# A change to a kernel

A Trainium2 kernel in raw Bass. Each change is traced through the code before it is run; then its result is given, and at the end why.

## The inputs

From the reference program:

~~~python
kernel_name = 'mk_vit_tower_d2_tok_img256_r4_cf2a62'
~~~

The reference program's inputs, by name, type and shape:

~~~text
x: float32 [4, 64, 64, 64]
L0_tok_qkv_w: float32 [192, 64]
L0_tok_qkv_b: float32 [192]
L0_tok_proj_w: float32 [64, 64]
L0_tok_proj_b: float32 [64]
L0_attn_W_qkv: float32 [192, 64]
L0_attn_W_proj: float32 [64, 64]
L0_attn_b_proj: float32 [64]
L0_attn_temperature: float32 [1]
L0_ffn_route_id: int32 [64]
L0_ffn_Wi: float32 [128, 64]
L0_ffn_bi: float32 [128]
L0_ffn_Wr: float32 [2, 16, 128, 128]
L0_ffn_br: float32 [2, 16, 128]
L0_ffn_Ws: float32 [2, 1, 128, 128]
L0_ffn_bs: float32 [2, 1, 128]
L0_ffn_Wo: float32 [64, 128]
L0_ffn_bo: float32 [64]
L1_attn_Wqkv: float32 [64, 192]
L1_attn_bqkv: float32 [192]
L1_ffn_weight: float32 [1, 8, 64, 64]
L1_ffn_proj_w: float32 [8, 64]
L1_ffn_proj_b: float32 [8]
L1_ffn_scale: float32 [1, 1, 64]
~~~

## The kernel

This version passes the check below. Parts that the changes do not touch are left out, as marked.

~~~python
from contextlib import ExitStack
import numpy as np
import concourse.bass as bass
from concourse import mybir
F32 = mybir.dt.float32
BF16 = mybir.dt.bfloat16
I32 = mybir.dt.int32
ALU = mybir.AluOpType
ACT = mybir.ActivationFunctionType
AX = mybir.AxisListType
P = 128
B, H, W, C = 4, 64, 64, 64
NH, HD = 8, 8
TOK = B * H * W
TILES = TOK // P
WIN = 8
QP = 4
NQ = QP * QP
HALF = 3
# ... lines 20 to 26 stand in the diff
TINY = 2.0 ** -126
HID, NEXP, NLAY = 128, 16, 2
NG = 8
EPS = 1e-5
ALPHA = 0.99
STRIPS = H // QP
# ... lines 33 to 38 stand in the diff
    ch = np.arange(C)
    half = HD // 2
    freq = (1.0 / 10000.0 ** (np.arange(0, half, 2, dtype=np.float32) / half)).astype(np.float32)
    _, use, d = head_rows()
    f = freq[(d % half) // 2]
# ... lines 44 to 54 left out
    row = np.arange(P)
    t["q_mask"] = ((row % C // HD)[:, None] == np.arange(NH)[None, :]).astype(np.float32)
    t["ones_h"] = np.broadcast_to(np.arange(4)[:, None] == np.arange(32)[None, :] // HD, (P, 4, 32)).astype(np.float32)
    keys = np.zeros((2, C, 8, KS, KS), np.float32)
    for x in range(2):
        for n in range(8):
            keys[x, HOT[x] + n, n] = 1
# ... lines 62 to 74 stand in the diff
    mask[:, 32 + KS:32 + 2 * KS] = np.where(far, BIG, 0.0)[:, None, None, :]
    for x in range(2):
        mask[x, EDGE[x]] = BIG
    mask = mask.reshape(P, P)
# ... lines 79 to 94 left out
def build(nc, a, out):
    ctx = ExitStack()
    with ctx:
        def sb(name, shape, dt=F32):
            return ctx.enter_context(nc.sbuf_tensor(name, shape, dt))
        def sem(name):
            return ctx.enter_context(nc.semaphore(name))
        bank = {n: ctx.enter_context(nc.psum_tensor("ps_" + n, [P, 512], F32)) for n in ("T", "J1", "AV", "OT")}
# ... lines 103 to 106 left out
        ident = sb("ident", [P, P])
# ... lines 108 to 115 left out
        w_kq2, w_v2, w_p2, bias2 = sb("w_kq2", [P, P]), sb("w_v2", [P, C]), sb("w_p2", [P, 4, C]), sb("bias2", [P, C])
        temp = sb("temp", [P, 1])
# ... lines 118 to 124 left out
        spread_f, spread = sb("spread_f", [P, 4 * P]), sb("spread", [P, 4 * P], BF16)
        lane_sum_f, lane_sum = sb("lane_sum_f", [P, 32]), sb("lane_sum", [P, 2, 32], BF16)
# ... lines 127 to 133 stand in the diff
        prob1, rec1, aT1 = sb("prob1", [P, 4, 512]), sb("rec1", [P, 256]), sb("aT1", [P, 512])
# ... lines 135 to 151 stand in the diff
        hidT = sb("hidT", [P, 3, 256])
        w_exp = sb("w_exp", [P, NLAY, HID + 1])
# ... lines 154 to 156 left out
        gates, xg = sb("gates", [P, 256]), sb("xg", [P, 1024], BF16)
        sgn = prob1[:, :, :].bitcast(BF16)
# ... lines 159 to 168 stand in the diff
        s_w = sem("weights_loaded")
        s_later = sem("later_weights_loaded")
# ... lines 171 to 182 left out
        def times(count, most=None):
            if isinstance(count, int):
                return max(min(count, most) if most else count, 0) + 1
            return count + 1
        s_settled = sem("settled")
        def settle(eng):
            eng.sem_inc(s_settled, 1)
        T1 = named("tok", "x_in", "xT_ps", "xT_sb", "qk_ps", "rope_mul", "rope", "k_ps", "k_sb", "v_ps", "v_sb", "max_ps", "max_done", "top_ps", "top_sb",
                   "scores", "exp_done", "av_done", "rec_done", "attn_out", "proj", "h_done")
        T2 = named("loc", "q_in", "k_in", "edge_in0", "edge_in1", "v_in0", "v_in1", "q_block", "k_patch", "max_ps", "max_done", "maxT", "negmax",
                   "scores", "exp_done", "av_done", "rec_done", "attn_out", "proj", "h_done")
        L = named("pre", "stats", "mv", "veps", "rstd", "xn", "xT_ps", "xT_sb", "kq_ps", "v_ps", "k_sb", "q_sb", "v_sb", "stored0", "stored1",
                  "padded", "biased")
# ... lines 196 to 208 left out
        def rows_of(x):
            return slice(C * x, C * (x + 1))
# ... lines 211 to 226 left out
            return ring(k - 1 if k < 6 else k, par)
        def strips_ahead(eng, front, strip):
# ... lines 229 to 239 stand in the diff
            with eng.Fori(1, NT // 2 - end) as j:
                part(j, 0)
                part(j, 1)
            for j in range(NT // 2 - end, NT // 2):
                part(j, 0)
                part(j, 1)
        def after(j, par):
            return (j, 1) if par == 0 else (j + 1, 0)
        def before(j, par):
            return (j, 0) if par == 1 else (j - 1, 1)
        NT = TOK // 512
        NS = TOK // 256
        block = ctx.enter_context(nc.Block())
        @block.sync
        def _(sp):
# ... lines 255 to 267 left out
            def x_in(i):
                sp.wait_ge(T1["xT_ps"], times(i))
                sp.dma_start(xin[:, :, :], x_v[:, bass.ds(i * 4, 4), :]).then_inc(T1["x_in"], 16)
# ... lines 271 to 273 left out
            for dst, src in loads:
                sp.dma_start(dst, src).then_inc(s_w, 16)
            for n, (dst, src) in enumerate(later):
                sp.dma_start(dst, src).then_inc(s_later, 16)
                if n % 8 == 7 and n < 24:
                    x_in(n // 8 + 1)
            with sp.Fori(4, NT) as i:
# ... lines 281 to 338 stand in the diff
                sp.wait_ge(FF["hid_sb"], times(i * 3))
                settle(sp)
                e = sp.value_load(route_x[0:1, bass.ds(i, 1)], min_val=0, max_val=NEXP)
                sp.dma_start(w_exp[:, :, :], experts[:, :, bass.ds(e, 1), :].rearrange("p l a n -> p l (a n)")).then_inc(FF["w_in"], 16)
            def store(i):
                sp.wait_ge(BN["y"], times(i + 1))
                settle(sp)
                sp.dma_start(o_v[:, bass.ds(i * 2, 2), :], yo[:, :, :]).then_inc(BN["stored"], 16)
# ... lines 347 to 365 left out
        def _(gp):
# ... lines 367 to 372 left out
            for stage in (T2, L):
                for signal in stage.values():
                    gp.sem_inc(signal, 1)
            for n, (dst, value) in enumerate(fills):
                if n:
                    gp.wait_ge(s_const, n)
                gp.memset(dst, value).then_inc(s_const, 1)
            gp.wait_ge(s_const, NCONST)
            gp.wait_ge(s_later, 16 * NLATER)
            gp.tensor_tensor(shared[:, :, 0:HID], shared[:, :, 0:HID],
                             ident[:, :].rearrange("p (a n) -> p a n", a=1).broadcast_to((P, NLAY, P)), ALU.add).then_inc(s_shared, 1)
            gp.wait_ge(s_shared, 1)
            for l in range(NLAY):
                if l:
                    gp.wait_ge(s_prep, l)
# ... lines 388 to 407 stand in the diff
                settle(gp)
                gp.tensor_tensor(q_block[:, par, :].rearrange("c (p h q) -> c p h q", h=NH, q=NQ),
                                 q_st[:, :].rearrange("c (p a q) -> c p a q", a=1, q=NQ).broadcast_to((P, 8, NH, NQ)),
                                 q_mask[:, :].rearrange("c (a h e) -> c a h e", a=1, e=1).broadcast_to((P, 8, NH, NQ)),
# ... lines 412 to 421 stand in the diff
            gp.memset(tile_b[PARTS:P, :, :], 0.0).then_inc(s_clear, 1)
            gp.wait_ge(s_clear, 2)
            def strips(j, par):
# ... lines 425 to 427 left out
                if e is not None:
                    inv_std("ffn", FF, e)
                    gp.wait_ge(FF["xn"], times((e + 1) * 2))
                    settle(gp)
                    gp.tensor_tensor(h[:, bass.ds(e * 2, 2), :], h[:, bass.ds(e * 2, 2), :],
                                     b_o[:, :].rearrange("p (a c) -> p a c", a=1).broadcast_to((P, 2, C)), ALU.add).then_inc(FF["biased"], 1)
# ... lines 434 to 437 left out
        def _(pe):
            def turn(src, width, n, q, k):
                settle(pe)
                for t in range(n):
                    mm = pe.transpose(bank["T"][0:width, t * P:(t + 1) * P], src(t), ident[:, :])
                mm.then_inc(q[k], 1)
            pe.sem_inc(T2["scores"], CREDIT)
            pe.sem_inc(T2["av_done"], CREDIT)
# ... lines 446 to 493 left out
            def tok_scores(i, par):
                pe.wait_ge(T1["top_sb"], times(i + 1))
                settle(pe)
                for g in range(2):
                    for p in range(4):
                        for e in range(2):
                            at = slice((p * 2 + e) * NKT, (p * 2 + e + 1) * NKT)
# ... lines 501 to 511 left out
            def tok_values(i, par):
# ... lines 513 to 520 left out
                for p in range(4):
                    for e in range(2):
                        for j in range(4):
                            at = slice((p * 2 + e) * NKT, (p * 2 + e + 1) * NKT)
# ... lines 525 to 527 left out
            def tok_project(i):
# ... lines 529 to 531 left out
                for y in range(4):
                    for y2 in range(2):
                        for ab in range(2):
                            at = 32 * (2 * y2 + ab)
# ... lines 536 to 538 left out
            def tok(j, par):
                i = j * 2 + par
                last = isinstance(i, int)
# ... lines 542 to 562 left out
            pairs(pe, tok)
# ... lines 564 to 594 stand in the diff
                n = 4 * NKL
                for x in range(2):
                    pe.matmul(m_loc[x][:, 0:n], top_half(q_rows[rows_of(x), :]), top_half(key_rows[rows_of(x), par, g * n:(g + 1) * n]), start=True, stop=False)
                for u in range(4):
                    for x in range(2):
                        at = 4 * g + u
# ... lines 601 to 607 stand in the diff
            def scores(j, par, g):
# ... lines 609 to 613 left out
                for u in range(4):
                    for x in range(2):
                        at = 4 * g + u
                        pe.matmul(s_loc[x][0:NKL, u * P:(u + 1) * P], top_half(key_rows[rows_of(x), par, at * NKL:(at + 1) * NKL]), mT[rows_of(x), par, :],
                                  start=True, stop=False)
                    for x in range(2):
                        at = 4 * g + u
                        mm = pe.matmul(s_loc[x][0:NKL, u * P:(u + 1) * P], key_patch[rows_of(x), par, at * NKL:(at + 1) * NKL],
                                       q_block[rows_of(x), par, at * P:(at + 1) * P], start=False, stop=True)
                mm.then_inc(T2["scores"], 1)
# ... lines 624 to 631 stand in the diff
                attn = bank["AV"][:, :].rearrange("m (a r p c) -> m p a r c", a=4, r=QP, c=QP)
                for hd in range(4):
                    for x in range(2):
                        for e in range(2):
                            m = slice(32 * (2 * x + e), 32 * (2 * x + e + 1))
                            at = prob1[0:NKL, 2 * g + x, :].rearrange("k (p h r c) -> k h p r c", p=4, h=NH, r=QP)[:, 4 * e + hd, :, :, :]
                            pe.matmul(sums[m, 4 * g:4 * g + 4, :, :], ones_h[0:NKL, hd, :], at, start=hd == 0, stop=hd == 3)
                for u in range(4):
                    for x in range(2):
                        for e in range(2):
                            m = slice(32 * (2 * x + e), 32 * (2 * x + e + 1))
# ... lines 643 to 649 stand in the diff
                for t in range(2):
                    for a4 in range(4):
                        for r in (2 * t, 2 * t + 1):
                            for x in range(2):
                                at = C * (r % 2) + 32 * x
                                mm = pe.matmul(bank["J1"][at:at + 32, t * C:(t + 1) * C], aT1[rows_of(x), a4 * P + 32 * r:a4 * P + 32 * (r + 1)],
# ... lines 656 to 681 stand in the diff
                turns = min(max(j, 0), NSTRIP + 3) if isinstance(j, int) else j
                def weights(k, half, d):
                    settle(pe)
                    for oh in range(2):
                        for a in range(2):
                            at = (2 * (k % 2) + a) * 4 + k // 2
                            mm = pe.matmul(d[:, a * 512 + oh * 256:a * 512 + (oh + 1) * 256], w_parts[:, at, oh, :, :].rearrange("r i o -> r (i o)"),
                                           x_parts[half][:, at * 256:(at + 1) * 256], start=True, stop=True)
                    mm.then_inc(BN["w_ps"], 1)
# ... lines 691 to 840 left out
        def _(act):
# ... lines 842 to 852 left out
            def tok_v(i, par):
                act.wait_ge(T1["v_ps"], times(i + 1))
                act.wait_ge(T1["av_done"], times(i - 1))
                for ab in range(2):
                    for e in range(2):
                        m = slice(C * ab, C * (ab + 1))
                        at = HD * (2 * e + ab)
                        act.activation(v_tok[par][m, :, 4 * e:4 * e + 4, at:at + HD],
                                       bank["T"][m, 0:256].rearrange("k (p h d) -> k p h d", p=4, d=HD)[:, :, 4 * e:4 * e + 4, :], ACT.Copy).then_inc(T1["v_sb"], 1)
            def tok(j, par):
                i = j * 2 + par
                last = isinstance(i, int)
                act.wait_ge(T1["top_ps"], times(i + 1))
                act.activation(top1_T[:, :], s_tok[3][:, 0:P], ACT.Copy, scale=-1.0).then_inc(T1["top_sb"], 1)
                act.wait_ge(T1["av_done"], times(i))
                for n in range(4):
                    act.wait_ge(T1["scores"], times(i * 2 + n // 2 + 1))
# ... lines 870 to 878 left out
            tok_turned(1)
# ... lines 880 to 913 stand in the diff
            def strips(j, par):
# ... lines 915 to 921 left out
                if p is not None:
                    act.wait_ge(BN["y_part"], times(p * 4 + 4))
                    act.wait_ge(BN["y_ps"], times(p))
                    act.activation(ysum[:, :], bank["AV"][:, 0:256], ACT.Copy).then_inc(BN["ysum"], 1)
                if f is not None or g is not None:
                    act.wait_ge(FF["xT_ps"], times(j))
                    act.activation(xfgT[:, :], bank["T"][:, 0:256], ACT.Copy).then_inc(FF["xT_sb"], 1)
# ... lines 929 to 956 left out
        def _(dve):
            def moments(name, q, i, src):
                stats, mv, veps, _ = ln_sb[name]
                n = stats.shape[1]
                for t in range(n):
                    dve.bn_stats(stats[:, t, :], src(t)).then_inc(q["stats"], 1)
                for t in range(n):
                    dve.wait_ge(q["stats"], times(i * n + t + 1))
                    settle(dve)
                    dve.bn_aggr(mv[:, t, :], stats[:, t, :]).then_inc(q["mv"], 1)
                dve.wait_ge(q["mv"], times((i + 1) * n))
                dve.tensor_scalar(veps[:, :], mv[:, :, 1], EPS, None, ALU.add).then_inc(q["veps"], 1)
            def normalize(name, q, i, src, dst, turned, count):
                _, mv, _, rstd = ln_sb[name]
                dve.wait_ge(q["rstd"], times(i + 1))
                dve.wait_ge(turned, times(count))
                for t in range(mv.shape[1]):
                    s = src(t)
                    d = dst(t)
                    if len(d.shape) == 3:
                        s = s.rearrange("p (a c) -> p a c", a=1).broadcast_to((P, 2, C))
                    dve.tensor_scalar(d, s, mv[:, t, 0:1], rstd[:, t:t + 1], ALU.subtract, ALU.mult).then_inc(q["xn"], 1)
            def rows(t0, n):
                return h[:, bass.ds(t0, n), :]
            def row(t0):
                return lambda t: h[:, bass.ds(t0 + t, 1), :].rearrange("p a c -> p (a c)")
# ... lines 983 to 1001 left out
                dve.tensor_tensor(t_cos[:, :], bank["T"][:, :], cos[:, :], ALU.mult).then_inc(T1["rope_mul"], 1)
                dve.tensor_tensor(t_sin[:, :], bank["J1"][:, :], sin[:, :], ALU.mult).then_inc(T1["rope_mul"], 1)
# ... lines 1004 to 1009 left out
                dve.tensor_tensor(rows(i * 4, 4), bank["OT"][:, 0:256].rearrange("p (t c) -> p t c", t=4),
                                  bias1[:, :].rearrange("p (a c) -> p a c", a=1).broadcast_to((P, 4, C)), ALU.add).then_inc(T1["h_done"], 1)
# ... lines 1012 to 1024 left out
            def tok(j, par):
                i = j * 2 + par
                last = isinstance(i, int)
# ... lines 1028 to 1035 left out
            tok_max(0)
            tok_rope(1, 1)
# ... lines 1038 to 1063 stand in the diff
                for x in range(2):
                    dve.tensor_reduce(m_sb[:, C * x + HOT[x] + 4 * g:C * x + HOT[x] + 4 * g + 4], m_loc[x][:, 0:4 * NKL].rearrange("p (u n) -> p u n", u=4),
                                      AX.X, ALU.max).then_inc(T2["max_done"], 1)
            def weigh(i):
                dve.wait_ge(T2["av_done"], credited((i + 1) * 2))
                dve.reciprocal(rec2[:, :], bank["OT"][:, 0:P]).then_inc(T2["rec_done"], 1)
                dve.wait_ge(T2["rec_done"], times(i + 1))
                dve.wait_ge(T2["proj"], times(i))
# ... lines 1072 to 1090 stand in the diff
            dve.wait_ge(T2["h_done"], times(NS))
            def add_rows(i, ps, q):
                dve.tensor_tensor(rows(i * 2, 2), bank[ps][:, 0:128].rearrange("p (t c) -> p t c", t=2), rows(i * 2, 2), ALU.add).then_inc(q["h_done"], 1)
            def gate_weights(j):
                if j == 0:
                    dve.tensor_copy(spread[:, :], spread_f[:, :]).then_inc(s_placed, 1)
                    dve.tensor_copy(lane_sum[:, 0, :], lane_sum_f[:, :]).then_inc(s_placed, 1)
                    dve.tensor_scalar(lane_sum[:, 1, :], lane_sum_f[:, :], 1.0 / TINY, None, ALU.mult).then_inc(s_placed, 1)
# ... lines 1099 to 1102 left out
                    dve.tensor_copy(w_high, w_bin).then_inc(s_placed, 1)
                    dve.wait_ge(s_placed, 4)
                    dve.tensor_tensor(w_rest, w_bin, w_high, ALU.subtract).then_inc(s_placed, 1)
# ... lines 1106 to 1135 left out
                    dve.tensor_scalar(gates[:, :], bank["T"][:, 0:256], b_gate[:, 0:1], 0.0, ALU.add, ALU.is_gt).then_inc(BN["gates"], 1)
                if b is not None:
                    dve.wait_ge(RT["out_ps"], times(b + 1))
                    dve.tensor_tensor(rows(b * 2, 2), bank["OT"][:, 256:384].rearrange("p (t c) -> p t c", t=2), rows(b * 2, 2), ALU.add).then_inc(RT["h_done"], 1)
# ... lines 1140 to 1150 left out
                    dve.tensor_tensor(ud3[:, :], bank["OT"][:, 0:256], decay_q[:, :], ALU.mult).then_inc(RT["ud"], 1)
# ... lines 1152 to 1154 left out
                    dve.tensor_tensor(ys[:, :, :], bank["T"][:, 256:256 + 2 * C].rearrange("p (t c) -> p t c", t=2),
                                      scale_bc[:, :].rearrange("p (a c) -> p a c", a=1).broadcast_to((P, 2, C)), ALU.mult).then_inc(BN["ys"], 1)
# ... lines 1157 to 1171 left out
                    dve.tensor_tensor(sd3[:, :, :], bank["OT"][:, 0:256].rearrange("p (t n) -> p t n", t=2),
                                      decay[:, :].rearrange("p (a n) -> p a n", a=1).broadcast_to((P, 2, P)), ALU.mult).then_inc(RT["sd"], 1)
# ... lines 1174 to 1181 left out
                    dve.tensor_tensor(rows(f * 2, 2), bank["J1"][:, 0:128].rearrange("p (t c) -> p t c", t=2), rows(f * 2, 2), ALU.add).then_inc(FF["h_done"], 1)
# ... lines 1183 to 1189 left out
NSTRIP = TOK // 256
# ... lines 1191 to 1193 left out
def kernel(x, L0_tok_qkv_w, L0_tok_qkv_b, L0_tok_proj_w, L0_tok_proj_b, L0_attn_W_qkv, L0_attn_W_proj, L0_attn_b_proj,
# ... lines 1195 to 1203 left out
    order = C * (use // 2) + (4 * (use % 2) + j) * HD + d
# ... lines 1205 to 1243 left out
~~~

## The check

Each version is built for the chip and then run in the instruction-level simulator with its race detector on. The run must end, and the outputs must be finite and agree with the reference within bounds. A version can fail by a data race, a semaphore race, a deadlock, NaN or inf, wrong values, a read of memory that it has not written, or a refusal by the build. The simulator fills memory that was never written with NaN and refuses most reads of bytes that still belong to an earlier tile.

## Change 1, to the kernel above

~~~diff
--- before.py
+++ after.py
@@ -20,7 +20,10 @@
 KS = QP + 2 * HALF
 NKL = KS * KS
 NKT = WIN * WIN
-PW = W + 2 * HALF
+PR = H + 2 * HALF
+NC = W // QP + 2
+ROW = QP * NC
+LEAD = 5
 EDGE = (C - 1, 0)
 HOT = (0, 1)
 BIG = 1.0e9
@@ -33,6 +36,11 @@
 def head_rows():
     r = np.arange(P)
     return r // 32, r % 32 // HD, r % HD
+def key_order():
+    order = []
+    for b, steps in ((1, (0, 1, 2)), (2, (0, 1, 2)), (0, (1, 2)), (3, (0, 1))):
+        order += [r * KS + QP * step + b - 1 for r in range(KS) for step in steps]
+    return order
 def shape_tables():
     t = {}
     t["ident"] = np.eye(P, dtype=np.float32)
@@ -62,13 +70,14 @@
     for k in range(KS):
         keys[:, 32 + k, :, k, :] = 1
         keys[:, 32 + KS + k, :, :, k] = 1
-    t["key_rows"] = keys.reshape(P, 8 * NKL)
+    order = key_order()
+    t["key_rows"] = keys.reshape(P, 8, NKL)[:, :, order].reshape(P, 8 * NKL)
     edge = np.zeros((STRIPS, 2, 8, KS, KS), np.float32)
     edge[:, 0, 0, :, :HALF] = 1
     edge[:, 1, 7, :, KS - HALF:] = 1
     edge[0, :, :, :HALF, :] = 1
     edge[STRIPS - 1, :, :, KS - HALF:, :] = 1
-    t["edge"] = edge.reshape(STRIPS, 2, 8 * NKL)
+    t["edge"] = edge.reshape(STRIPS, 2, 8, NKL)[:, :, :, order].reshape(STRIPS, 2, 8 * NKL)
     far = np.abs(np.arange(KS)[:, None] - HALF - np.arange(QP)[None, :]) > HALF
     mask = np.zeros((2, C, NH, QP, QP), np.float32)
     mask[:, 32:32 + KS] = np.where(far, BIG, 0.0)[:, None, :, None]
@@ -127,7 +136,7 @@
         half_sum_f, half_sum, scale_bc = sb("half_sum_f", [P, C]), sb("half_sum", [P, C], BF16), sb("scale_bc", [P, C])
         route_i, route_f, route_ok, route_x = sb("route_i", [1, 64], I32), sb("route_f", [1, 64]), sb("route_ok", [1, 64]), sb("route_x", [1, 64], I32)
         minus_half = sb("minus_half", [P, 4])
-        zeros = sb("zeros", [C, HALF * PW])
+        zeros = sb("zeros", [C, 4 * C])
         xin = sb("xin", [P, 4, C])
         xT = sb("xT", [P, 512])
         t_cos, t_sin, rot = sb("t_cos", [P, 512]), sb("t_sin", [P, 512]), sb("rot", [P, 2, 512])
@@ -135,17 +144,17 @@
         top1, top1_T = sb("top1", [P, 4, 32]), sb("top1_T", [P, P], BF16)
         tile_a, tile_b = sb("tile_a", [P, 2, 1024]), sb("tile_b", [P, 2, 1024])
         q_block, v_patch = tile_a, tile_b[0:NKL, :, :].rearrange("k a (p c) -> k a p c", c=C)
-        key_st, key_patch, key_rows = sb("key_st", [P, KS * PW]), sb("key_patch", [P, 2, 8 * NKL]), sb("key_rows", [P, 2, 8 * NKL])
+        key_st, key_patch, key_rows = sb("key_st", [P, KS * ROW]), sb("key_patch", [P, 2, 8 * NKL]), sb("key_rows", [P, 2, 8 * NKL])
         q_st = sb("q_st", [P, P])
         m_sb, mT = sb("m_sb", [P, P]), sb("mT", [P, 2, P], BF16)
         rec2 = sb("rec2", [P, P])
         rstd_warm = sb("table_warm", [P, 1])
-        xn = sb("xn", [P, 4, C])
-        xnp = sb("xnp", [P, 2, 512])
-        kpad, q_sb, v_sb = sb("kpad", [C, 2, WIN * PW]), sb("q_sb", [P, 2, 512]), sb("v_sb", [P, 2, 4, C])
+        xn = sb("xn", [P, 2, C])
+        xnp = sb("xnp", [P, 2, 256])
+        kpad, q_sb, v_sb = sb("kpad", [C, 2, QP * ROW]), sb("q_sb", [P, 2, 256]), sb("v_sb", [P, 2, 2, C])
         xfgT, xrT = sb("xfgT", [P, 256]), sb("xrT", [P, 256])
         ln_sb = {}
-        for n, t in (("pre", 4), ("ffn", 2), ("ret", 2), ("bin", 2)):
+        for n, t in (("pre", 2), ("ffn", 2), ("ret", 2), ("bin", 2)):
             ln_sb[n] = (sb("stats_" + n, [P, t, 6]), sb("mv_" + n, [P, t, 2]), sb("veps_" + n, [P, t]), sb("rstd_" + n, [P, t]))
         xn_fg, xn_r = sb("xn_fg", [P, 2, P]), sb("xn_r", [P, 2, P])
         keep = sb("keep", [P, 2, NSTRIP])
@@ -159,10 +168,10 @@
         x_parts = [tile_a[:, :, :].rearrange("p a n -> p (a n)").bitcast(BF16), tile_b[:, :, :].rearrange("p a n -> p (a n)").bitcast(BF16)]
         PARTS = 96
         w_bin, w_rest = key_patch[0:PARTS, :, :].rearrange("p a n -> p (a n)")[:, 0:1024], key_rows[0:PARTS, :, :].rearrange("p a n -> p (a n)")[:, 0:1024]
-        w_high, w_mid, w_sel = rot[0:PARTS, 0, :].bitcast(BF16), rot[0:PARTS, 1, :].bitcast(BF16), q_sb[0:PARTS, 0, :].bitcast(BF16)
+        w_high, w_mid, w_sel = rot[0:PARTS, 0, :].bitcast(BF16), rot[0:PARTS, 1, :].bitcast(BF16), q_sb[0:PARTS, :, :].rearrange("p a n -> p (a n)").bitcast(BF16)
         ysum, ys, yo = sb("ysum", [P, 256], BF16), sb("ys", [P, 2, C]), sb("yo", [P, 2, C])
-        k_d = nc.dram_tensor("k_d", (B, C, PW * PW), F32, kind="Internal").ap()
-        v_d = nc.dram_tensor("v_d", (B, PW * PW, C), F32, kind="Internal").ap()
+        k_d = nc.dram_tensor("k_d", (B, C, PR * ROW), F32, kind="Internal").ap()
+        v_d = nc.dram_tensor("v_d", (B, PR * ROW, C), F32, kind="Internal").ap()
         q_d = nc.dram_tensor("q_d", (NSTRIP, P, P), F32, kind="Internal").ap()
         x_v = a["x"].rearrange("b (t y) w c -> (y w) (b t) c", y=2)
         o_v = out.rearrange("b (t p) c -> p (b t) c", p=P)
@@ -229,11 +238,20 @@
             front()
             strip(0, 0)
             strip(0, 1)
-            with eng.Fori(1, NSTRIP // 2 - 1) as j:
+            full = (NSTRIP - LEAD - 1) // 2
+            with eng.Fori(1, full) as j:
                 strip(j, 0)
                 strip(j, 1)
-            strip(NSTRIP // 2 - 1, 0)
-            strip(NSTRIP // 2 - 1, 1)
+            for j in range(full, NSTRIP // 2):
+                strip(j, 0)
+                strip(j, 1)
+        def ahead(j, par):
+            i = j * 2 + par
+            m = i + LEAD
+            return m if not isinstance(i, int) or m < NSTRIP else None
+        def made(j, par):
+            i = j * 2 + par
+            return min(i + LEAD + 1, NSTRIP) if isinstance(i, int) else i + LEAD + 1
         def pairs(eng, part, end=1):
             part(0, 0)
             part(0, 1)
@@ -281,58 +299,83 @@
                 x_in(i)
             sp.wait_ge(s_const, NCONST)
             for b in range(B):
-                for at in (0, (PW - HALF) * PW):
-                    sp.dma_start(k_d[b, :, at:at + HALF * PW], zeros[:, :]).then_inc(L["padded"], 16)
-                    sp.dma_start(v_d[b, at:at + HALF * PW, :].rearrange("n c -> (n c)").rearrange("(p n) -> p n", p=C), zeros[:, :]).then_inc(L["padded"], 16)
-                inner = v_d[b, HALF * PW:(PW - HALF) * PW, :].rearrange("(r w) c -> r w c", w=PW)
-                for at in (0, PW - HALF):
-                    sp.dma_start(inner[:, at:at + HALF, :], zeros[:, 0:HALF * C].rearrange("r (w c) -> r w c", c=C)).then_inc(L["padded"], 16)
-            def store_rows(b, w, par):
-                i = b * WIN + w
-                sp.wait_ge(L["k_sb"], times(i + 1))
+                for at in (0, (PR - HALF) * ROW):
+                    sp.dma_start(k_d[b, :, at:at + HALF * ROW], zeros[:, 0:HALF * ROW]).then_inc(L["padded"], 16)
+                    sp.dma_start(v_d[b, at:at + HALF * ROW, :].rearrange("n c -> (n c)").rearrange("(p n) -> p n", p=C), zeros[:, 0:HALF * ROW]).then_inc(L["padded"], 16)
+                inner = v_d[b, HALF * ROW:(PR - HALF) * ROW, :].rearrange("(p g n) c -> p g n c", g=QP, n=NC)
+                for at in (0, NC - 1):
+                    sp.dma_start(inner[:, :, at, :], zeros[:, :].rearrange("p (g c) -> p g c", c=C)).then_inc(L["padded"], 16)
+            def store_rows(b, s, m, par):
+                sp.wait_ge(L["k_sb"], times(m + 1))
                 settle(sp)
-                sp.dma_start(k_d[bass.ds(b, 1), :, bass.ds((w * WIN + HALF) * PW, WIN * PW)].rearrange("a c n -> (a c) n"),
+                sp.dma_start(k_d[bass.ds(b, 1), :, bass.ds((s * QP + HALF) * ROW, QP * ROW)].rearrange("a c n -> (a c) n"),
                              kpad[:, par, :]).then_inc(L["stored%d" % par], 16)
-                sp.wait_ge(L["q_sb"], times((i + 1) * 2))
+                sp.wait_ge(L["q_sb"], times(m + 1))
                 settle(sp)
-                sp.dma_start(q_d[bass.ds(i * 2, 2), :, :].rearrange("t (x c) n -> c (t x) n", c=C),
+                sp.dma_start(q_d[bass.ds(m, 1), :, :].rearrange("t (x c) n -> c (t x) n", c=C),
                              q_sb[C:P, par, :].rearrange("c (a n) -> c a n", n=P)).then_inc(L["stored%d" % par], 16)
-                sp.wait_ge(L["v_sb"], times(i + 1))
+                sp.wait_ge(L["v_sb"], times(m + 1))
                 settle(sp)
-                for y in range(2):
-                    dst = v_d[bass.ds(b, 1), bass.ds((w * WIN + HALF + y) * PW, 7 * PW), :].rearrange("a n c -> (a n) c")
-                    sp.dma_start(bass.AP(dst.tensor, dst.offset + HALF * C, [[C, W], [2 * PW * C, 4], [1, C]]),
-                                 v_sb[C * y:C * (y + 1), par, :, :]).then_inc(L["stored%d" % par], 16)
-            with sp.Fori(0, B) as b:
-                with sp.Fori(0, WIN // 2) as half:
-                    store_rows(b, half * 2, 0)
-                    store_rows(b, half * 2 + 1, 1)
-            for par in range(2):
-                sp.wait_ge(L["stored%d" % par], times(32 * NT))
-            sp.wait_ge(L["padded"], times(16 * 6 * B))
-            sp.wait_ge(T1["av_done"], times(NT))
-            def strip_in(b, s, par):
-                i = b * STRIPS + s
-                sp.wait_ge(T2["k_patch"], times(i))
+                for t in range(2):
+                    dst = v_d[bass.ds(b, 1), bass.ds((s * QP + HALF + 2 * t) * ROW, 2 * ROW), :].rearrange("a n c -> (a n) c")
+                    sp.dma_start(bass.AP(dst.tensor, dst.offset + C, [[NC * C, 2 * QP], [C, W // QP], [1, C]]),
+                                 v_sb[:, par, t, :]).then_inc(L["stored%d" % par], 16)
+            def stored(pair, par):
+                sp.wait_ge(L["stored%d" % par], times((pair + 1) * 64))
+            def keys_in(b, s, i):
+                sp.wait_ge(T2["k_patch"], times(i * 2))
                 settle(sp)
                 for x in range(2):
-                    n = KS * PW - 32 * x
-                    sp.dma_start(key_st[rows_of(x), 0:n], k_d[bass.ds(b, 1), :, bass.ds(s * (QP * PW) + 32 * x, n)].rearrange("a c n -> (a c) n")).then_inc(T2["k_in"], 16)
+                    n = KS * ROW - 8 * x
+                    sp.dma_start(key_st[rows_of(x), 0:n], k_d[bass.ds(b, 1), :, bass.ds(s * (QP * ROW) + 8 * x, n)].rearrange("a c n -> (a c) n")).then_inc(T2["k_in"], 16)
                 sp.wait_ge(T2["q_block"], times(i))
                 settle(sp)
                 sp.dma_start(q_st[:, :], q_d[bass.ds(i, 1), :, :].rearrange("a r n -> (a r) n")).then_inc(T2["q_in"], 16)
+            def edge_in(s, i, par):
                 sp.wait_ge(T2["scores"], credited((i - 1) * 2))
                 settle(sp)
                 sp.dma_start(key_rows[EDGE[0]:C + EDGE[1] + 1, par, :], a["edge"][bass.ds(s, 1), :, :].rearrange("a x n -> (a x) n")).then_inc(T2["edge_in%d" % par], 16)
+            def values_in(b, s, i, par):
                 sp.wait_ge(T2["av_done"], credited((i - 1) * 2))
                 settle(sp)
-                for r in range(KS):
-                    src = v_d[bass.ds(b, 1), bass.ds((s * QP + r) * PW, PW), :].rearrange("a n c -> (a n) c")
-                    sp.dma_start(v_patch[r * KS:(r + 1) * KS, par, :, :], bass.AP(src.tensor, src.offset, [[C, KS], [QP * C, 16], [1, C]])).then_inc(T2["v_in%d" % par], 16)
-            with sp.Fori(0, B) as b:
-                with sp.Fori(0, STRIPS // 2) as pair:
-                    strip_in(b, pair * 2, 0)
-                    strip_in(b, pair * 2 + 1, 1)
+                at = 0
+                for column, first, steps in ((1, 0, 3), (2, 0, 3), (0, 1, 2), (3, 0, 2)):
+                    src = v_d[bass.ds(b, 1), bass.ds(s * (QP * ROW) + column * NC + first, NC), :].rearrange("a n c -> (a n) c")
+                    sp.dma_start(v_patch[at:at + KS * steps, par, :, :].rearrange("k a c -> k (a c)"),
+                                 bass.AP(src.tensor, src.offset, [[ROW * C, KS], [C, steps], [1, (W // QP) * C]])).then_inc(T2["v_in%d" % par], 16)
+                    at += KS * steps
+            def strip_io(b, s, pair, par):
+                i = b * STRIPS + s
+                whole = isinstance(s, int)
+                last = whole and isinstance(b, int) and b == B - 1
+                edge_in(s, i, par)
+                if not last or s + 1 < STRIPS:
+                    over = whole and s + 1 == STRIPS
+                    if not last or s + 2 < STRIPS:
+                        stored(b * (STRIPS // 2) + pair + 1, par)
+                    keys_in(b + 1 if over else b, 0 if over else s + 1, i + 1)
+                values_in(b, s, i, par)
+                if not last or s + 3 < STRIPS:
+                    over = whole and s + 3 >= STRIPS
+                    store_rows(b + 1 if over else b, s + 3 - STRIPS if over else s + 3, i + 3, 1 - par)
+            def image(b):
+                with sp.Fori(0, STRIPS // 2 - 2) as pair:
+                    strip_io(b, pair * 2, pair, 0)
+                    strip_io(b, pair * 2 + 1, pair, 1)
+                for pair in (STRIPS // 2 - 2, STRIPS // 2 - 1):
+                    strip_io(b, pair * 2, pair, 0)
+                    strip_io(b, pair * 2 + 1, pair, 1)
+            sp.wait_ge(T1["av_done"], times(NT))
+            store_rows(0, 0, 0, 0)
+            store_rows(0, 1, 1, 1)
+            sp.wait_ge(L["padded"], times(16 * 6 * B))
+            stored(0, 0)
+            stored(0, 1)
+            keys_in(0, 0, 0)
+            store_rows(0, 2, 2, 0)
+            with sp.Fori(0, B - 1) as b:
+                image(b)
+            image(B - 1)
             sp.wait_ge(s_prep, 2)
             sp.wait_ge(s_route, 3)
             def weights_in(i):
@@ -388,20 +431,21 @@
                 gp.tensor_tensor(experts[:, l, :, :], experts[:, l, :, :],
                                  shared[:, l, :].rearrange("p (a n) -> p a n", a=1).broadcast_to((P, NEXP + 1, HID + 1)), ALU.add).then_inc(s_prep, 1)
             gp.wait_ge(s_prep, NLAY)
-            def patches(buf):
+            def patches(buf, at, columns, steps):
                 v = buf[:, :]
-                return bass.AP(v.tensor, v.offset, [list(v.ap[0]), [QP, 8], [PW, KS], [1, KS]])
+                return bass.AP(v.tensor, v.offset + at, [list(v.ap[0]), [1, 8], [columns, 2], [ROW, KS], [1, steps]])
             def inv_std(name, q, i):
                 _, _, veps, rstd = ln_sb[name]
                 gp.wait_ge(q["veps"], times(i + 1))
                 gp.tensor_tensor(rstd[:, :], veps[:, :], minus_half[:, 0:veps.shape[1]], ALU.pow).then_inc(q["rstd"], 1)
-            with gp.Fori(0, NT) as i:
-                inv_std("pre", L, i)
-                gp.wait_ge(L["xn"], times((i + 1) * 4))
+            def norm_and_bias(m):
+                inv_std("pre", L, m)
+                bias_rows(m)
+            def bias_rows(m):
+                gp.wait_ge(L["xn"], times((m + 1) * 2))
                 settle(gp)
-                gp.tensor_tensor(h[:, bass.ds(i * 4, 4), :], h[:, bass.ds(i * 4, 4), :],
-                                 bias2[:, :].rearrange("p (a c) -> p a c", a=1).broadcast_to((P, 4, C)), ALU.add).then_inc(L["biased"], 1)
-            gp.wait_ge(T1["scores"], times(NT * 2))
+                gp.tensor_tensor(h[:, bass.ds(m * 2, 2), :], h[:, bass.ds(m * 2, 2), :],
+                                 bias2[:, :].rearrange("p (a c) -> p a c", a=1).broadcast_to((P, 2, C)), ALU.add).then_inc(L["biased"], 1)
             def strip_patches(i, par):
                 gp.wait_ge(T2["q_in"], times((i + 1) * 16))
                 gp.wait_ge(T2["scores"], credited((i - 1) * 2))
@@ -412,10 +456,26 @@
                                  ALU.mult).then_inc(T2["q_block"], 1)
                 gp.wait_ge(T2["k_in"], times((i + 1) * 32))
                 settle(gp)
-                gp.tensor_copy(key_patch[:, par, :].rearrange("c (p r w) -> c p r w", p=8, r=KS), patches(key_st)).then_inc(T2["k_patch"], 1)
-            with gp.Fori(0, NS, 2) as i:
-                strip_patches(i, 0)
-                strip_patches(i + 1, 1)
+                keys = key_patch[:, par, :].rearrange("c (p n) -> c p n", p=8)
+                gp.tensor_copy(keys[:, :, 0:6 * KS].rearrange("c p (b r w) -> c p b r w", b=2, r=KS), patches(key_st, NC, NC, 3)).then_inc(T2["k_patch"], 1)
+                gp.tensor_copy(keys[:, :, 6 * KS:10 * KS].rearrange("c p (b r w) -> c p b r w", b=2, r=KS), patches(key_st, 1, 3 * NC - 1, 2)).then_inc(T2["k_patch"], 1)
+            def front():
+                for m in range(LEAD + 1):
+                    norm_and_bias(m)
+                gp.wait_ge(T1["scores"], times(NT * 2))
+                strip_patches(0, 0)
+                strip_patches(1, 1)
+            def strip(j, par):
+                i = j * 2 + par
+                m = made(j, par)
+                nxt = not isinstance(i, int) or i + 2 < NS
+                if not isinstance(m, int) or m < NS:
+                    inv_std("pre", L, m)
+                if nxt:
+                    strip_patches(i + 2, par)
+                if not isinstance(m, int) or m < NS:
+                    bias_rows(m)
+            strips_ahead(gp, front, strip)
             gp.wait_ge(T2["h_done"], times(NS))
             gp.memset(tile_a[PARTS:P, :, :], 0.0).then_inc(s_clear, 1)
             gp.wait_ge(s_clear, 1)
@@ -564,31 +624,31 @@
             tok_project(NT - 1)
             pe.wait_ge(s_later, 16 * NLATER)
             pe.wait_ge(s_const, NCONST)
-            def pre_turn(i):
-                pe.wait_ge(L["xn"], times((i + 1) * 4))
-                pe.wait_ge(L["xT_sb"], times(i))
-                turn(lambda t: xn[:, t, :], C, 4, L, "xT_ps")
-            def pre(j, par):
-                i = j * 2 + par
-                if not isinstance(i, int) or i + 1 < NT:
-                    pre_turn(i + 1)
-                pe.wait_ge(L["xT_sb"], times(i + 1))
-                pe.wait_ge(L["k_sb"], times(i))
-                pe.wait_ge(L["q_sb"], times(i * 2))
-                settle(pe)
-                pe.matmul(bank["J1"][:, :], w_kq2[:, :], xnp[:, par, :], start=True, stop=True).then_inc(L["kq_ps"], 1)
-                pe.wait_ge(L["v_sb"], times(i))
-                settle(pe)
-                for t in range(4):
-                    mm = pe.matmul(bank["J2"][:, t * C:(t + 1) * C], xnp[:, par, t * P:(t + 1) * P], w_v2[:, :], start=True, stop=True)
+            def pre_turn(m):
+                pe.wait_ge(L["xn"], times((m + 1) * 2))
+                pe.wait_ge(L["xT_sb"], times(m))
+                settle(pe)
+                for t in range(2):
+                    mm = pe.transpose(bank["T"][0:C, 256 + t * P:256 + (t + 1) * P], xn[:, t, :], ident[:, :])
+                mm.then_inc(L["xT_ps"], 1)
+            def pre_values(m, par):
+                pe.wait_ge(L["xT_sb"], times(m + 1))
+                pe.wait_ge(L["v_sb"], times(m))
+                settle(pe)
+                for t in range(2):
+                    mm = pe.matmul(bank["OT"][:, 256 + t * C:256 + (t + 1) * C], xnp[:, par, t * P:(t + 1) * P], w_v2[:, :], start=True, stop=True)
                 mm.then_inc(L["v_ps"], 1)
-            pre_turn(0)
-            pairs(pe, pre)
+            def pre_keys(m, par, added):
+                pe.wait_ge(L["k_sb"], times(m))
+                pe.wait_ge(L["q_sb"], times(m))
+                pe.wait_ge(T2["h_done"], times(added))
+                settle(pe)
+                pe.matmul(bank["J1"][:, 256:512], w_kq2[:, :], xnp[:, par, :], start=True, stop=True).then_inc(L["kq_ps"], 1)
             def peak(j, par, g):
                 i = j * 2 + par
                 if g == 0:
                     pe.wait_ge(T2["q_block"], times(i + 1))
-                    pe.wait_ge(T2["k_patch"], times(i + 1))
+                    pe.wait_ge(T2["k_patch"], times((i + 1) * 2))
                     pe.wait_ge(T2["edge_in%d" % par], times((j + 1) * 16))
                 pe.wait_ge(T2["max_done"], times(i * 4 + 2 * g))
                 settle(pe)
@@ -601,7 +661,8 @@
                         mm = pe.matmul(m_loc[x][:, u * NKL:(u + 1) * NKL], top_half(q_block[rows_of(x), par, at * P:(at + 1) * P]),
                                        top_half(key_patch[rows_of(x), par, at * NKL:(at + 1) * NKL]), start=False, stop=u == 3)
                 mm.then_inc(T2["max_ps"], 1)
-            def turn_maxima(i):
+            def turn_maxima(i, turned):
+                pe.wait_ge(L["xT_sb"], times(turned))
                 pe.wait_ge(T2["max_done"], times((i + 1) * 4))
                 pe.wait_ge(T2["negmax"], times(i))
                 pe.transpose(bank["T"][:, 0:P], m_sb[:, :], ident[:, :]).then_inc(T2["maxT"], 1)
@@ -624,8 +685,9 @@
             def values(j, par, g):
                 i = j * 2 + par
                 if g == 0:
-                    pe.wait_ge(T2["v_in%d" % par], times((j + 1) * 16 * KS))
+                    pe.wait_ge(T2["v_in%d" % par], times((j + 1) * 64))
                     pe.wait_ge(T2["attn_out"], times(i))
+                    pe.wait_ge(L["v_sb"], times(made(j, par)))
                 pe.wait_ge(T2["exp_done"], times(i * 4 + 2 * g + 2))
                 settle(pe)
                 sums = bank["OT"][:, 0:P].rearrange("m (r p c) -> m p r c", r=QP, c=QP)
@@ -643,7 +705,9 @@
                             at = prob1[0:NKL, 2 * g + x, u * P + C * e:u * P + C * (e + 1)].rearrange("k (a r c) -> k a r c", a=4, r=QP)
                             mm = pe.matmul(attn[m, 4 * g + u, :, :, :], v_patch[:, par, 8 * x + 4 * g + u, 32 * e:32 * (e + 1)], at, start=True, stop=True)
                 mm.then_inc(T2["av_done"], 1)
-            def project(i):
+            def project(i, taken):
+                pe.wait_ge(L["k_sb"], times(taken))
+                pe.wait_ge(L["q_sb"], times(taken))
                 pe.wait_ge(T2["attn_out"], times(i + 1))
                 pe.wait_ge(T2["h_done"], times(i))
                 settle(pe)
@@ -656,26 +720,37 @@
                                                w_p2[rows_of(x), a4, :], start=a4 == 0, stop=a4 == 3)
                 mm.then_inc(T2["proj"], 1)
             def front():
+                for m in range(LEAD):
+                    pre_turn(m)
+                    pre_values(m, m % 2)
+                    pre_keys(m, m % 2, 0)
                 peak(0, 0, 0)
                 peak(0, 0, 1)
-                turn_maxima(0)
+                turn_maxima(0, LEAD)
             def strip(j, par):
                 i = j * 2 + par
+                m = ahead(j, par)
                 first, last = isinstance(i, int) and i == 0, isinstance(i, int) and i == NS - 1
                 scores(j, par, 0)
+                if not last:
+                    peak(*after(j, par), 0)
+                if m is not None:
+                    pre_turn(m)
                 if not first:
-                    project(i - 1)
+                    project(i - 1, min(i + LEAD, NS) if isinstance(i, int) else i + LEAD)
+                if m is not None:
+                    pre_values(m, 1 - par)
                 scores(j, par, 1)
                 if not last:
-                    peak(*after(j, par), 0)
+                    peak(*after(j, par), 1)
                 values(j, par, 0)
+                if m is not None:
+                    pre_keys(m, 1 - par, i)
                 if not last:
-                    peak(*after(j, par), 1)
+                    turn_maxima(i + 1, made(j, par))
                 values(j, par, 1)
-                if not last:
-                    turn_maxima(i + 1)
             strips_ahead(pe, front, strip)
-            project(NS - 1)
+            project(NS - 1, NS)
             pe.matmul(bank["AV"][:, C:C + P], w_qT[:, :], w_kT[:, :], start=True, stop=True).then_inc(s_qk, 1)
             def strips(j, par):
                 f, r, g, n, q, p = (inside(j - k) for k in (1, 2, 4, 5, 6, 7))
@@ -880,34 +955,44 @@
             pairs(act, tok)
             act.wait_ge(s_later, 16 * NLATER)
             act.wait_ge(s_const, NCONST)
-            def pre_turned(i, par):
-                act.wait_ge(L["xT_ps"], times(i + 1))
-                act.wait_ge(L["v_ps"], times(i - 1))
-                act.activation(xnp[0:C, par, :], bank["T"][0:C, :], ACT.Copy).then_inc(L["xT_sb"], 1)
-            def pre(j, par):
-                i = j * 2 + par
-                if not isinstance(i, int) or i + 1 < NT:
-                    pre_turned(i + 1, 1 - par)
-                act.wait_ge(L["kq_ps"], times(i + 1))
-                act.wait_ge(L["stored%d" % par], times(j * 64))
-                act.activation(kpad[:, par, :].rearrange("c (r w) -> c r w", w=PW)[:, :, HALF:HALF + W],
-                               bank["J1"][0:C, :].rearrange("c (r w) -> c r w", w=W), ACT.Copy).then_inc(L["k_sb"], 1)
-                act.wait_ge(L["v_ps"], times(i + 1))
-                act.activation(v_sb[:, par, :, :], bank["J2"][:, 0:256].rearrange("p (t c) -> p t c", t=4), ACT.Copy).then_inc(L["v_sb"], 1)
-            pre_turned(0, 0)
-            pairs(act, pre)
+            def pre_turned(m, par):
+                act.wait_ge(L["xT_ps"], times(m + 1))
+                act.wait_ge(L["kq_ps"], times(m - 1))
+                act.activation(xnp[0:C, par, :].rearrange("c (r b q) -> c r b q", r=QP, b=QP),
+                               bank["T"][0:C, 256:512].rearrange("c (r q b) -> c r b q", r=QP, b=QP), ACT.Copy).then_inc(L["xT_sb"], 1)
+            def pre_values(m, pair, par):
+                act.wait_ge(L["v_ps"], times(m + 1))
+                act.wait_ge(L["stored%d" % par], times(pair * 64))
+                act.activation(v_sb[:, par, :, :], bank["OT"][:, 256:384].rearrange("p (t c) -> p t c", t=2), ACT.Copy).then_inc(L["v_sb"], 1)
+            def pre_keys(m, pair, par):
+                act.wait_ge(L["kq_ps"], times(m + 1))
+                act.wait_ge(L["stored%d" % par], times(pair * 64))
+                act.activation(kpad[:, par, :].rearrange("c (g q) -> c g q", q=NC)[:, :, 1:1 + W // QP],
+                               bank["J1"][0:C, 256:512].rearrange("c (g q) -> c g q", q=W // QP), ACT.Copy).then_inc(L["k_sb"], 1)
             def neg_max(i, par):
                 act.wait_ge(T2["maxT"], times(i + 1))
                 act.activation(mT[:, par, :], bank["T"][:, 0:P], ACT.Copy, scale=-1.0).then_inc(T2["negmax"], 1)
             def front():
+                for m in range(LEAD):
+                    pre_turned(m, m % 2)
+                    pre_values(m, m // 2, m % 2)
+                    pre_keys(m, m // 2, m % 2)
                 neg_max(0, 0)
             def strip(j, par):
                 i = j * 2 + par
-                for g in range(2):
+                m = ahead(j, par)
+                def weights(g):
                     act.wait_ge(T2["scores"], credited(i * 2 + g + 1))
                     act.wait_ge(T2["av_done"], credited((i - 1) * 2 + g + 1))
                     for x in range(2):
                         act.activation(prob1[0:NKL, 2 * g + x, :], s_loc[x][0:NKL, :], ACT.Exp).then_inc(T2["exp_done"], 1)
+                weights(0)
+                if m is not None:
+                    pre_turned(m, 1 - par)
+                    pre_values(m, j + 2 + par, 1 - par)
+                weights(1)
+                if m is not None:
+                    pre_keys(m, j + 2 + par, 1 - par)
                 if not isinstance(i, int) or i + 1 < NS:
                     neg_max(i + 1, 1 - par)
             strips_ahead(act, front, strip)
@@ -1038,26 +1123,16 @@
             pairs(dve, tok)
             tok_rows(NT - 1)
             routes()
-            def pre_norm(i):
-                normalize("pre", L, i, row(i * 4), lambda t: xn[:, t, :], L["xT_ps"], i)
-            def pre(j, par):
-                i = j * 2 + par
-                last = isinstance(i, int)
-                if not last or i + 1 < NT:
-                    pre_norm(i + 1)
-                if not last or i + 2 < NT:
-                    moments("pre", L, i + 2, row((i + 2) * 4))
-                dve.wait_ge(L["kq_ps"], times(i + 1))
-                dve.wait_ge(L["stored%d" % par], times(j * 64))
-                for t in range(2):
-                    dve.tensor_scalar(q_sb[C:P, par, t * 256:(t + 1) * 256].rearrange("c (p r w) -> c p r w", p=16, r=QP),
-                                      bank["J1"][C:P, t * 256:(t + 1) * 256].rearrange("c (r p w) -> c p r w", p=16, r=QP),
-                                      temp[C:P, :], float(HD ** -0.5), ALU.mult, ALU.mult).then_inc(L["q_sb"], 1)
-            moments("pre", L, 0, row(0))
-            pre_norm(0)
-            moments("pre", L, 1, row(4))
-            pairs(dve, pre)
-            dve.wait_ge(L["biased"], times(NT))
+            def pre_norm(m):
+                normalize("pre", L, m, row(m * 2), lambda t: xn[:, t, :], L["xT_ps"], m)
+            def pre_moments(m):
+                moments("pre", L, m, row(m * 2))
+            def pre_queries(m, pair, par):
+                dve.wait_ge(L["kq_ps"], times(m + 1))
+                dve.wait_ge(L["stored%d" % par], times(pair * 64))
+                dve.tensor_scalar(q_sb[C:P, par, :].rearrange("c (p r w) -> c p r w", p=16, r=QP),
+                                  bank["J1"][C:P, 256:512].rearrange("c (r w p) -> c p r w", p=16, r=QP),
+                                  temp[C:P, :], float(HD ** -0.5), ALU.mult, ALU.mult).then_inc(L["q_sb"], 1)
             def maxima(i, g):
                 dve.wait_ge(T2["max_ps"], times(i * 2 + g + 1))
                 dve.wait_ge(T2["maxT"], times(i))
@@ -1072,19 +1147,38 @@
                 dve.tensor_tensor(aT1[:, :].rearrange("m (a n) -> m a n", a=4), bank["AV"][:, :].rearrange("m (a n) -> m a n", a=4),
                                   rec2[:, :].rearrange("m (a n) -> m a n", a=1).broadcast_to((P, 4, P)), ALU.mult).then_inc(T2["attn_out"], 1)
             def residual(i):
+                dve.wait_ge(L["biased"], times(i + 1))
                 dve.wait_ge(T2["proj"], times(i + 1))
                 dve.tensor_tensor(rows(i * 2, 2), bank["J1"][:, 0:128].rearrange("p (t c) -> p t c", t=2), rows(i * 2, 2), ALU.add).then_inc(T2["h_done"], 1)
             def front():
+                pre_moments(0)
+                pre_norm(0)
+                pre_moments(1)
+                for m in range(LEAD):
+                    pre_norm(m + 1)
+                    if m + 2 <= LEAD:
+                        pre_moments(m + 2)
+                    pre_queries(m, m // 2, m % 2)
                 maxima(0, 0)
                 maxima(0, 1)
             def strip(j, par):
                 i = j * 2 + par
+                m = ahead(j, par)
+                nxt = made(j, par)
+                more = not isinstance(nxt, int) or nxt < NS
                 first, last = isinstance(i, int) and i == 0, isinstance(i, int) and i == NS - 1
+                if not last:
+                    maxima(i + 1, 0)
                 if not first:
                     residual(i - 1)
+                if more:
+                    pre_moments(nxt)
                 if not last:
-                    maxima(i + 1, 0)
                     maxima(i + 1, 1)
+                if m is not None:
+                    pre_queries(m, j + 2 + par, 1 - par)
+                if more:
+                    pre_norm(nxt)
                 weigh(i)
             strips_ahead(dve, front, strip)
             residual(NS - 1)
~~~

### Trace

1. Diff order.
- Constants: PR=70, NC=18, ROW=72, LEAD=5; `key_order` permutes `key_rows` and `edge`.
- Buffers: `zeros` [64,256], `key_st` [128,720], `xn` [128,2,64], `xnp` and `q_sb` [128,2,256], `kpad` [64,2,288], `v_sb` [128,2,2,64], pre statistics of width 2, a `w_sel` view, `k_d`/`v_d` in phase order.
- `strips_ahead`, `ahead`, `made`: the loop shape.
- SP: padding, `store_rows`, `keys_in`, `values_in`, `strip_io`.
- GP: two copies per strip, norms interleaved.
- PE: pre pass at half width in T[256:512], OT[256:384], J1[256:512]; extra waits.
- ACT and DVE: matching pieces; the big `biased` wait becomes one per strip.

2. Layout. Pixel w=4n+b sits at b*18+1+n. Patch p, key column k is pixel 4p-3+k, so the slot is b*18+p+step with k+1=4*step+b. `QP * step + b - 1` inverts this: b=1 gives 0,4,8; b=2 gives 1,5,9; b=0 with steps 1,2 gives 3,7; b=3 gives 2,6. Ten columns, 100 keys in order (b, r, step).
`patches(key_st, NC, NC, 3)` starts at 18 and strides 18 (b=1,2). `patches(key_st, 1, 3 * NC - 1, 2)` starts at 1, then 54 (b=0 step 1; b=3 step 0). These match. The upper half is loaded 8 slots on and holds 712 elements; the highest read is 648+54+7+1=710. The copy has four free dims, which the 4-D operand layout in the Trainium skill's SBUF page has room for.

3. Values. ACT permutes `(r q b)` to `(r b q)`, so the partition of `v_sb` is (r,b,q). The store strides `[[NC*C, 8],[C,16],[1,C]]` from slot 1; r advances 4*18=72. The load takes rows (r, step) and 16*64 contiguous elements, in the same order as the keys. Queries read `(r w p)` into `(p r w)`: correct.
Does the DMA accept (128,64) against (8,16,64), and (30,1024) against (10,3,1024)? Counts and element order agree (8192; 30720). The Trainium skill does not say how the builder compares shapes; this stays a residual doubt.

4. Padding. The top and bottom rows are 216 slots; v needs 216*64=64*216 elements. `inner` has 64*4*18 slots, and slots 0 and 17 of each phase are filled from 4*64 zeros. Six DMAs per image match `16 * 6 * B`. The margins of `kpad` and `zeros` rely on fills in omitted lines, and so do the constant rows of `xnp`.

5. Loop bounds. full=(64-5-1)//2=29. Fori covers i=2..57 and the static part 58..63. `ahead(29,0)`=63, then None. `made` at i=57 is 63 and at i=58 is 64, so no more norms. The front makes norms 0..5 and products 0..4; strip 0 adds norm 6 and product 5. ACT's pair j+2+par equals m//2 and the buffer is 1-par: m=5 gives pair 2, buffer 1. Correct.

6. DRAM ordering. keys_in(i+1) needs stored strips up to i+2. At i=0, `stored(1, 0)` asks for 128, four DMAs of 16 twice, which is strips 0 and 2. At i=1, stored1 covers 3. At s=15 of image b the wait is pair 8b+8, parity 1: the next image's strip 1; its strip 0 was awaited at s=14. In the last image s=13 awaits strip 63, and s=14 drops the wait. store_rows(i+3) writes padded rows from 4i+15 within an image, while keys_in(i+1) ends at 4i+13. At s=13, 14 and 15 the store goes to the next image. No overlap.
Can the counts of two in-flight stores mix on one semaphore? Store i+3 shares its semaphore with i+1, whose full count was awaited in strip i-1. The ambiguity the DMA page warns of does not arise.

7. Counts: `k_patch` now rises by 2, and `times(i * 2)` and `times((i + 1) * 2)` follow. v_in rises 64 per strip and PE waits `(j + 1) * 64`. xn gives 2 per strip. q_sb gives 1, its waits no longer doubled.

8. Bank T. pre_turn(i+5) could meet neg_max(i) reading T[0:128]. scores(i,0) comes first and uses mT, but its own waits stand in omitted lines 609-613 and are untouched. In the other direction `pe.wait_ge(L["xT_sb"], times(turned))`, turned=i+6, closes ACT's read of strip i+5 before turn_maxima(i+1).

9. Bank OT. pre_values follows project(i-1), which waits `attn_out` i, so the reciprocal of strip i-1 has finished. values(i,0) waits `v_sb` `made`=i+6, so ACT has read strip i+5. Strip 0 has no earlier reciprocal. The first write in OT meets T1's last `tok_rows`: PE needs xT_sb, then xn, which DVE issues after those rows; the skill's PSUM page makes VectorE's queue strict FIFO. `start=True` clears bits outside any open sums group.

10. Bank J1. project(i-1) waits k_sb and q_sb i+5, covering m=i+4, whose product was in strip i-1. pre_keys(i+5) waits h_done i, so residual(i-1) is finished. ACT reads partitions 0..63 and DVE 64..127, different quadrants. At the end `project(NS - 1, NS)` waits for 64: reached.

11. Buffer reuse. xnp of m-2: ACT waits `kq_ps` m-1, issued after its value matmul. kpad, v_sb and q_sb wait stored. xn: pre_norm(m) waits xT_ps m. rstd(m+1) follows `bias_rows(m)`, which waits for xn(m). veps(m+1) follows norm(m), which needed rstd(m). residual(i) waits biased i+1. w_sel on q_sb: strips 62 and 63 were awaited by SP before keys that feed the last strips.

12. Deadlock in front? ACT pre_keys(2) and (3) need stores 0 and 1, issued before the pads. m=4 needs store 2, issued after keys_in(0), which needs no patch. GP must finish norm 5 before patch 0: norm 5 needs turn 4, then xT_sb of 3; neither needs store 3. Store 3 waits keys_in(1), hence patch 0. No cycle.

13. Deadlock in a middle strip i? peak(i+1,0) needs edge_in(i+1): SP first passes values_in(i) (av_done of i-2) and store i+3, whose products were PE strip i-2. It also needs patch i+1, GP strip i-1, which needs veps(i+5), from DVE strip i-1 after project(i-2). values(i,0) needs v_sb(i+5), which ACT does between weights(0) and weights(1). pre_keys needs residual(i-1), which follows maxima(i+1,0), already fed. turn_maxima needs maxima(i+1,1), fed by peak(i+1,1). values(i,1) needs weights(1), which ACT issues before pre_keys. All go forward; the last strips only remove work.

14. Space falls overall: xn, xnp, q_sb and v_sb shrink by several KiB against about 264 added bytes. `w_sel` keeps 512 fp32 words.

15. Weighing. No fault was found. The riskiest new access is the v projection in bank OT beside the sums, closed by `pe.wait_ge(L["v_sb"], times(made(j, par)))` and by project's `attn_out` wait. Residual doubts are the unequal DMA shapes and the omitted fills. The forecast is that the version passes.

Verdict before the run: it passes the check (chance of passing: 82 in 100).

### Result

The version passed the check. It also gave the right result on a Trainium2 chip.

## Why change 1 passed

A near version deadlocked:

~~~text
DeadlockException: Deadlock detected!
simulate(): machine quiescent with 5 timeline(s) still parked — deadlock:
  Core 0: PE waits for SP, SP waits for PE.
  The program has branches, so an instruction said to be still to come may never run.
  Core 0: PE is stuck at I-3981 (EventSemaphore, just before kernel.py:700): loc_v_in0 (Sem138) is 65 and must be >= 161. SP I-295 (DMACopy, kernel.py:344) adds 16 on each pass of its loop, and SP is stuck in that loop at I-284; 23 more instructions would add to it.
[cut]
~~~

From that version to this one:

~~~diff
--- before.py
+++ after.py
@@ -686,5 +686,5 @@
                 i = j * 2 + par
                 if g == 0:
-                    pe.wait_ge(T2["v_in%d" % par], times((j + 1) * 16 * KS))
+                    pe.wait_ge(T2["v_in%d" % par], times((j + 1) * 64))
                     pe.wait_ge(T2["attn_out"], times(i))
                     pe.wait_ge(L["v_sb"], times(made(j, par)))
~~~

The easiest place to break was the handoff of `v_patch` from SP to PE. The old loop issued one copy per key row, `KS` = 10 in all, so a strip raised its semaphore by 160. `values_in` now issues four copies, one per phase column, 3+3+2+2 steps of ten rows, which fill 100 partitions and add 4 × 16 = 64. The consumer must count the same, and `pe.wait_ge(T2["v_in%d" % par], times((j + 1) * 64))` does.

The near version kept `times((j + 1) * 16 * KS)`. For strip 0 that is 161, while `loc_v_in0` stood at 65: the initial 1 plus one strip's 64. The next additions to that semaphore belong to strip 2, and its `values_in` first waits for `av_done` of strip 0, which PE signals only after the wait it is parked on. Hence "PE waits for SP, SP waits for PE". The message does not print SP's wait; this one is the likely one.

The count of 64 is also safe against mixing two transfers: strip i+2's copies wait for `av_done` of strip i, so two strips' loads on one semaphore are not in flight together. The deciding rules are the code's own counts and, from the DMA page, that only the full increment means the data landed.

The trace in hindsight. The forecast was right. Step 7 decided it: "v_in rises 64 per strip and PE waits `(j + 1) * 64`", which is exactly what the near version broke. Steps 12 and 13 looked for wait cycles and found none. One detail of step 12 is false: it says that stores 0 and 1 are issued before the pads, but SP issues the padding DMAs first and `store_rows(0, 0, 0, 0)` and `store_rows(0, 1, 1, 1)` after them; only the wait on `L["padded"]` follows those stores. The conclusion of no cycle stands, since the padding DMAs wait only for `s_const`. Steps 4 and 8 rested on omitted lines (the fills, and the waits in `scores`); step 13 also used `credited`, whose definition is omitted. The result settles the doubt of step 3: the build accepts (128,64) against (8,16,64) and (30,1024) against (10,3,1024), and the values come out right. It also settles the fills of `zeros`, the `kpad` margins and the constant rows of `xnp` in step 4. Step 15 named bank OT as the riskiest access; no printed run tests that wait by removing it.

To carry over. When a change regroups one load into a different number of DMAs, recount the increments per pass (copies × 16) and compare them with every wait on that semaphore, including whether the missing increments could only come from a pass that the waiter itself must release.
